# A change to a kernel

A Trainium2 kernel in Tile for eight cores. Each change is traced through the code before it is run; then its result is given, and at the end why.

## The inputs

From the reference program:

~~~python
kernel_name = 'mk_flamingo_gated_d1_seqx_r4_0173ec'
~~~

The reference program's inputs, by name, type and shape, before any split over the cores:

~~~text
x: bfloat16 [4, 512, 256]
ctx_1024: bfloat16 [4, 512, 256]
g_xattn: bfloat16 [1]
g_ffn: bfloat16 [1]
L0_xattn_Wq: bfloat16 [256, 256]
L0_xattn_bq: bfloat16 [256]
L0_xattn_Wk: bfloat16 [256, 256]
L0_xattn_bk: bfloat16 [256]
L0_xattn_Wv: bfloat16 [256, 256]
L0_xattn_bv: bfloat16 [256]
L0_xattn_Wo: bfloat16 [256, 256]
L0_xattn_bo: bfloat16 [256]
L0_ffn_w_router: bfloat16 [256, 8]
L0_ffn_fc1_w: bfloat16 [8, 256, 512]
L0_ffn_fc2_w: bfloat16 [8, 256, 256]
L0_ffn_gate_w: bfloat16 [256, 512]
L0_ffn_up_w: bfloat16 [256, 512]
L0_ffn_down_w: bfloat16 [512, 256]
~~~

## The kernel

This version passes the check below.

~~~python
from contextlib import ExitStack
from concourse import mybir
from concourse.masks import make_identity
import concourse.bass as bass
AF = mybir.ActivationFunctionType
ALU = mybir.AluOpType
AX = mybir.AxisListType
ET = mybir.EngineType
BF = mybir.dt.bfloat16
F32 = mybir.dt.float32
F32R = mybir.dt.float32r
SAFE = 280.0
def input_shard_spec():
    return {
        "x": (("core_a", "core_b"), "hbm", None),
        "ctx_1024": (("core_a", "core_b"), None, None),
    }
def kernel(tc, ins, outs):
    nc = tc.nc
    out = outs[0]
    with (
        tc.sbuf_pool(name="const", bufs=1) as cst,
        tc.sbuf_pool(name="work", bufs=2) as wk,
        tc.sbuf_pool(name="pp", bufs=8) as ppool,
        tc.psum_pool(name="ps_m", bufs=2) as ps_m,
        tc.psum_pool(name="ps_o", bufs=1) as ps_o,
        tc.psum_pool(name="ps_y", bufs=1) as ps_y,
        ExitStack() as late,
    ):
        early = ExitStack()
        ps_s = early.enter_context(tc.psum_pool(name="ps_s", bufs=2))
        x_sb = cst.tile([128, 2, 256], BF, name="x_sb")
        c_sb = cst.tile([128, 4, 256], BF, name="c_sb")
        w_sb = {n: cst.tile([128, 2, 256], BF, name=n) for n in ("Wk", "Wq", "Wv", "Wo")}
        def wload(eng, n):
            eng.dma_start(out=w_sb[n][:], in_=ins["L0_xattn_" + n][:, :].rearrange("(t p) d -> p t d", p=128))
        def wload_half(eng, n, t):
            eng.dma_start(out=w_sb[n][:, t, :], in_=ins["L0_xattn_" + n][t * 128:(t + 1) * 128, :])
        xv = ins["x"][0].rearrange("(t p) d -> t p d", p=128)
        cv = ins["ctx_1024"][0].rearrange("(t p) d -> p t d", p=128)
        rows = cst.tile([1, 4, 256], BF, name="rows")
        def row_load(i, n):
            nc.sync.dma_start(out=rows[:, i, :], in_=ins["L0_xattn_" + n][None, :])
        nc.sync.dma_start(out=x_sb[:, 0, :], in_=xv[0])
        wload_half(nc.scalar, "Wk", 0)
        nc.sync.dma_start(out=c_sb[:, 0:2, :], in_=cv[:, 0:2])
        wload_half(nc.scalar, "Wq", 0)
        nc.scalar.preload_act_table(AF.Exp)
        nc.sync.dma_start(out=c_sb[:, 2:4, :], in_=cv[:, 2:4])
        row_load(0, "bq")
        wload_half(nc.sync, "Wk", 1)
        wload_half(nc.sync, "Wq", 1)
        wload(nc.sync, "Wv")
        nc.sync.dma_start(out=x_sb[:, 1, :], in_=xv[1])
        row_load(1, "bv")
        row_load(2, "bo")
        grow = cst.tile([1, 2], BF, name="grow")
        nc.sync.dma_start(out=grow[:, 0:1], in_=ins["g_xattn"][None, :])
        nc.sync.dma_start(out=grow[:, 1:2], in_=ins["g_ffn"][None, :])
        wload(nc.sync, "Wo")
        wr = cst.tile([128, 2, 8], BF, name="wr")
        nc.sync.dma_start(out=wr[:], in_=ins["L0_ffn_w_router"][:, :].rearrange("(t p) e -> p t e", p=128))
        gate = cst.tile([128, 2, 512], BF, name="gate")
        up = cst.tile([128, 2, 512], BF, name="up")
        down = cst.tile([128, 4, 256], BF, name="down")
        fc1 = cst.tile([128, 8, 2, 512], BF, name="fc1")
        fc2 = cst.tile([128, 8, 2, 256], BF, name="fc2")
        nc.sync.dma_start(out=gate[:], in_=ins["L0_ffn_gate_w"][:, :].rearrange("(t p) e -> p t e", p=128))
        nc.sync.dma_start(out=up[:], in_=ins["L0_ffn_up_w"][:, :].rearrange("(t p) e -> p t e", p=128))
        nc.sync.dma_start(out=down[:], in_=ins["L0_ffn_down_w"][:, :].rearrange("(t p) e -> p t e", p=128))
        for e in range(0, 8, 2):
            nc.sync.dma_start(out=fc1[:, e:e + 2], in_=ins["L0_ffn_fc1_w"][e:e + 2].rearrange("e (t p) f -> p e t f", p=128))
            nc.sync.dma_start(out=fc2[:, e:e + 2], in_=ins["L0_ffn_fc2_w"][e:e + 2].rearrange("e (t p) f -> p e t f", p=128))
        warm = cst.tile([128, 512], BF, name="warm")
        nc.vector.memset(warm[:], 0.0)
        ident = cst.tile([128, 128], BF, name="ident")
        make_identity(nc, ident[:])
        mhalf = cst.tile([128, 1], F32, name="mhalf")
        nc.vector.memset(mhalf[:], -0.5)
        ones = cst.tile([1, 128], BF, name="ones")
        nc.vector.memset(ones[:], 1.0)
        c256 = cst.tile([128, 128], BF, name="c256")
        nc.vector.memset(c256[:], 1.0 / 256.0)
        vaug = cst.tile([128, 4, 16, 17], BF, name="vaug")
        nc.vector.memset(vaug[:, :, :, 16:17], 1.0)
        vaug2 = cst.tile([128, 4, 2, 2, 8, 17], BF, name="vaug2")
        pw = ps_s.tile([128, 512], F32, name="s")
        for _ in range(5):
            nc.tensor.matmul(pw[:], lhsT=warm[:, 0:128], rhs=warm[:], start=True, stop=True)
        identf = cst.tile([128, 128], F32, name="identf")
        def ln_stats(src, tag):
            st = wk.tile([128, 6], F32, name="st" + tag)
            nc.vector.bn_stats(out=st[:], in_=src)
            return ln_rest(st, tag)
        def ln_rest(st, tag):
            mv = wk.tile([128, 2], F32, name="mv" + tag)
            nc.vector.bn_aggr(out=mv[:], in_=st[:])
            rs = wk.tile([128, 1], F32, name="rs" + tag)
            ve = wk.tile([128, 1], F32, name="ve" + tag)
            nc.vector.tensor_scalar(out=ve[:], in0=mv[:, 1:2], scalar1=1e-5, scalar2=None, op0=ALU.add)
            nc.gpsimd.tensor_tensor(out=rs[:], in0=ve[:], in1=mhalf[:], op=ALU.pow)
            return mv, rs
        def ln_apply(dst, src, mv, rs):
            nc.vector.tensor_scalar(out=dst, in0=src, scalar1=mv[:, 0:1], scalar2=rs[:], op0=ALU.subtract, op1=ALU.mult)
        def transpose_w(pool, tag, dst, src):
            pt = pool.tile([128, 2, 256], BF, name=tag)
            for ib in range(2):
                for ob in range(2):
                    nc.tensor.transpose(pt[:, ib, ob * 128:(ob + 1) * 128], src[:, ob, ib * 128:(ib + 1) * 128], ident[:])
            nc.vector.tensor_copy(out=dst[:], in_=pt[:])
        def transpose_half(pool, tag, dst, src, ob):
            pt = pool.tile([128, 2, 128], BF, name=tag)
            for ib in range(2):
                nc.tensor.transpose(pt[:, ib, :], src[:, ob, ib * 128:(ib + 1) * 128], ident[:])
            nc.vector.tensor_copy(out=dst[:, :, ob * 128:(ob + 1) * 128], in_=pt[:])
        xln = cst.tile([128, 2, 256], BF, name="xln")
        wkT, wqT, wvT = [cst.tile([128, 2, 256], BF, name=n) for n in ("wkT", "wqT", "wvT")]
        woT = cst.tile([128, 2, 256], F32R, name="woT")
        woTb = cst.tile([128, 2, 256], BF, name="woTb")
        ctxT = cst.tile([128, 2, 512], BF, name="ctxT")
        kT = cst.tile([128, 2, 512], BF, name="kT")
        qn = cst.tile([128, 2, 2, 128], BF, name="qn")
        qz = cst.tile([128, 2, 2, 8, 128], BF, name="qz")
        bqc = cst.tile([128, 2], F32, name="bqc")
        cn = cst.tile([128, 2, 2, 8, 16], F32, name="cn")
        def ctx_transpose(hf, pool, tag, copy):
            pt = pool.tile([128, 2, 256], BF, name=tag)
            for ib in range(2):
                for t in range(2):
                    nc.tensor.transpose(pt[:, ib, t * 128:(t + 1) * 128], c_sb[:, 2 * hf + t, ib * 128:(ib + 1) * 128], ident[:])
            copy(out=ctxT[:, :, hf * 256:(hf + 1) * 256], in_=pt[:])
        def xtrans(t, pool, tag, copy=nc.vector.tensor_copy):
            xT = wk.tile([128, 2, 128], BF, name="xT")
            pt = pool.tile([128, 2, 128], BF, name=tag)
            for ib in range(2):
                nc.tensor.transpose(pt[:, ib, :], xln[:, t, ib * 128:(ib + 1) * 128], ident[:])
            copy(out=xT[:], in_=pt[:])
            return xT
        def kproj(b, pool, tag):
            pk = pool.tile([128, 512], F32, name=tag)
            for hf in range(2):
                for ib in range(2):
                    ks = slice(hf * 256, (hf + 1) * 256)
                    nc.tensor.matmul(pk[:, ks], lhsT=wkT[:, ib, b * 128:(b + 1) * 128], rhs=ctxT[:, ib, ks], start=ib == 0, stop=ib == 1)
            return pk
        def qproj(t, b, xT, first=False):
            pq = ps_m.tile([128, 128], F32, name="m")
            for ib in range(2):
                nc.tensor.matmul(pq[:], lhsT=wqT[:, ib, b * 128:(b + 1) * 128], rhs=xT[:, ib, :], start=ib == 0, stop=ib == 1)
            if first:
                nc.vector.scalar_tensor_tensor(
                    out=qz[:, b, t, 0:2, :], in0=pq[:].unsqueeze(1).to_broadcast([128, 2, 128]), scalar=bqc[:, b:b + 1],
                    in1=hfull[:, 0:2, :], op0=ALU.add, op1=ALU.mult)
            nc.vector.tensor_scalar(out=qn[:, b, t, :], in0=pq[:], scalar1=bqc[:, b:b + 1], scalar2=None, op0=ALU.add)
        def qmask(t, b, h, n, eng=nc.vector):
            eng.tensor_tensor(
                out=qz[:, b, t, h:h + n, :], in0=qn[:, b, t:t + 1, :].to_broadcast([128, n, 128]),
                in1=hfull[:, h:h + n, :], op=ALU.mult)
        def vproj(kb):
            pv = ps_m.tile([128, 256], F32, name="m")
            for ib in range(2):
                nc.tensor.matmul(pv[:], lhsT=ctxT[:, ib, kb * 128:(kb + 1) * 128], rhs=wvT[:, ib, :], start=ib == 0, stop=ib == 1)
            nc.vector.tensor_copy(out=vaug[:, kb, :, 0:16], in_=pv[:].rearrange("p (h s) -> p h s", s=16))
        class Att:
            def __init__(self, t):
                self.t = t
                self.p = {}
            def scores(self, i):
                b, h = i // 4, (2 * i) % 8
                s = ps_s.tile([128, 4, 256], F32, name="s")
                for kb in range(4):
                    nc.tensor.matmul(
                        s[:, kb, :], lhsT=kT[:, b, kb * 128:(kb + 1) * 128],
                        rhs=qz[:, b, self.t, h:h + 2, :].rearrange("p h q -> p (h q)"), start=True, stop=True)
                p = ppool.tile([128, 4, 2, 128], BF, name="p")
                nc.scalar.activation(out=p[:].rearrange("p k h q -> p (k h q)"), in_=s[:].rearrange("p k q -> p (k q)"), func=AF.Exp, scale=0.25)
                self.p[i] = p
            def pv(self, i):
                if i == 0:
                    self.po = (ps_y if self.t else ps_o).tile([128, 16, 17], F32, name="y" if self.t else "po")
                p = self.p.pop(i)
                for hh in range(2):
                    h = 2 * i + hh
                    for kb in range(4):
                        nc.tensor.matmul(self.po[:, h, :], lhsT=p[:, kb, hh, :], rhs=vaug[:, kb, h, :], start=kb == 0, stop=kb == 3)
            def normalise(self):
                rc = wk.tile([128, 16], F32, name="rc")
                nc.vector.reciprocal(out=rc[:], in_=self.po[:, :, 16])
                nc.vector.tensor_tensor(
                    out=cn[:, :, self.t], in0=self.po[:, :, 0:16].rearrange("p (b h) s -> p b h s", b=2),
                    in1=rc[:].rearrange("p (b h) -> p b h", b=2).unsqueeze(3).to_broadcast([128, 2, 8, 16]), op=ALU.mult)
        def safe_attention():
            cnv = cn[:].rearrange("p b t h s -> p b (t h) s")
            qzv = qz[:].rearrange("p b t h q -> p b (t h) q")
            vv = vaug2[:].rearrange("p k b t h s -> p k b (t h) s")
            for t in range(2):
                nc.vector.tensor_copy(out=vaug2[:, :, :, t], in_=vaug[:].rearrange("p k (b h) s -> p k b h s", b=2))
            for b in range(2):
                with tc.For_i(0, 16) as i:
                    vh = wk.tile([128, 4, 17], BF, name="vh")
                    nc.vector.tensor_copy(out=vh[:], in_=vv[:, :, b, bass.ds(i, 1), :].rearrange("p k a s -> p k (a s)"))
                    s = ps_m.tile([128, 512], F32, name="m")
                    nc.tensor.matmul(s[:], lhsT=qzv[:, b, bass.ds(i, 1), :].rearrange("p a q -> p (a q)"), rhs=kT[:, b, :], start=True, stop=True)
                    nm = wk.tile([128, 1], F32, name="nm")
                    nc.vector.reduce_max(out=nm[:], in_=s[:], axis=AX.X)
                    nc.vector.tensor_scalar(out=nm[:], in0=nm[:], scalar1=-0.25, scalar2=None, op0=ALU.mult)
                    p = wk.tile([128, 512], BF, name="psafe")
                    nc.scalar.activation(out=p[:], in_=s[:], func=AF.Exp, scale=0.25, bias=nm[:])
                    ptp = ps_m.tile([128, 4, 128], BF, name="m")
                    for kb in range(4):
                        nc.tensor.transpose(ptp[:, kb, :], p[:, kb * 128:(kb + 1) * 128], ident[:])
                    pT = wk.tile([128, 4, 128], BF, name="psafeT")
                    nc.vector.tensor_copy(out=pT[:], in_=ptp[:])
                    po = ps_o.tile([128, 17], F32, name="po")
                    for kb in range(4):
                        nc.tensor.matmul(po[:], lhsT=pT[:, kb, :], rhs=vh[:, kb, :], start=kb == 0, stop=kb == 3)
                    rc = wk.tile([128, 1], F32, name="rcs")
                    nc.vector.reciprocal(out=rc[:], in_=po[:, 16:17])
                    nc.vector.tensor_scalar(out=cnv[:, b, bass.ds(i, 1), :].rearrange("p a s -> p (a s)"), in0=po[:, 0:16], scalar1=rc[:], scalar2=None, op0=ALU.mult)
        tg = cst.tile([128, 2], F32, name="tg")
        borow = cst.tile([1, 256], BF, name="borow")
        wrc = cst.tile([128, 2, 8], F32, name="wrc")
        class Post:
            def __init__(self, t):
                self.t = t
                self.x1 = wk.tile([128, 256], F32, name="x1")
                self.x2T = wk.tile([128, 2, 128], BF, name="x2T")
                self.x2s = wk.tile([128, 8, 2, 128], BF, name="x2s")
                self.se = wk.tile([128, 8], BF, name="se")
            def run(self, copy):
                t, x1, x2T = self.t, self.x1, self.x2T
                ptt = (ps_o if t else ps_m).tile([128, 2, 128], F32, name="po" if t else "m")
                for ib in range(2):
                    nc.tensor.transpose(ptt[:, ib, :], cn[:, ib, t].rearrange("p h s -> p (h s)"), identf[:])
                cT = wk.tile([128, 2, 128], F32R, name="cT")
                nc.vector.tensor_copy(out=cT[:], in_=ptt[:])
                px = ps_m.tile([128, 256], F32, name="m")
                nc.tensor.matmul(px[:], lhsT=ones[:], rhs=borow[:], start=True, stop=False)
                yield
                for ib in range(2):
                    nc.tensor.matmul(px[:], lhsT=cT[:, ib, :], rhs=woT[:, ib, :], start=False, stop=ib == 1)
                nc.vector.scalar_tensor_tensor(out=x1[:], in0=px[:], scalar=tg[:, 0:1], in1=x_sb[:, t, :], op0=ALU.mult, op1=ALU.add)
                mv, rs = ln_stats(x1[:], "b")
                yield
                p1 = ps_m.tile([128, 2, 128], F32, name="m")
                for ib in range(2):
                    nc.tensor.transpose(p1[:, ib, :], x1[:, ib * 128:(ib + 1) * 128], identf[:])
                x1T = wk.tile([128, 2, 128], F32, name="x1T")
                copy(out=x1T[:], in_=p1[:])
                x2 = wk.tile([128, 256], BF, name="x2")
                ln_apply(x2[:], x1[:], mv, rs)
                yield
                pl = ps_m.tile([128, 8], F32, name="m")
                for ib in range(2):
                    nc.tensor.matmul(pl[:], lhsT=x1T[:, ib, :], rhs=wrc[:, ib, :], start=ib == 0, stop=ib == 1)
                p2 = ps_m.tile([128, 2, 128], BF, name="m")
                for ib in range(2):
                    nc.tensor.transpose(p2[:, ib, :], x2[:, ib * 128:(ib + 1) * 128], ident[:])
                nc.vector.tensor_copy(out=x2T[:], in_=p2[:])
                mx = wk.tile([128, 8], F32, name="mx")
                nc.vector.max(out=mx[:], in_=pl[:])
                df = wk.tile([128, 1], F32, name="df")
                nc.vector.tensor_scalar(out=df[:], in0=mx[:, 0:1], scalar1=mx[:, 1:2], scalar2=rs[:], op0=ALU.subtract, op1=ALU.mult)
                th = wk.tile([128, 1], F32, name="th")
                nc.scalar.activation(out=th[:], in_=df[:], func=AF.Tanh, scale=0.5)
                m1 = wk.tile([128, 8], F32, name="m1")
                nc.vector.tensor_scalar(out=m1[:], in0=pl[:], scalar1=mx[:, 0:1], scalar2=None, op0=ALU.is_ge)
                c2 = wk.tile([128, 8], F32, name="c2")
                nc.vector.tensor_scalar(out=c2[:], in0=pl[:], scalar1=mx[:, 1:2], scalar2=0.5, op0=ALU.is_ge, op1=ALU.mult)
                dd = wk.tile([128, 8], F32, name="dd")
                nc.vector.tensor_tensor(out=dd[:], in0=m1[:], in1=c2[:], op=ALU.subtract)
                nc.vector.scalar_tensor_tensor(out=self.se[:], in0=dd[:], scalar=th[:], in1=c2[:], op0=ALU.mult, op1=ALU.add)
            def spread(self, hf, copy, pool=(1, 3)):
                x2T, se = self.x2T, self.se
                sb = wk.tile([128, 4, 128], BF, name="sb")
                pe = ps_o.tile([128, 4, 128], F32, name="po")
                for q in range(4):
                    e = 4 * hf + q
                    nc.tensor.matmul(pe[:, q, :], lhsT=se[:, e:e + 1].to_broadcast([128, 128]), rhs=ident[:], start=True, stop=True)
                copy(out=sb[:], in_=pe[:])
                for q in range(4):
                    e = 4 * hf + q
                    eng = nc.gpsimd if q in pool else nc.vector
                    eng.tensor_tensor(out=self.x2s[:, e], in0=x2T[:], in1=sb[:, q:q + 1, :].to_broadcast([128, 2, 128]), op=ALU.mult)
        class Ffn:
            def __init__(self, post):
                self.post = post
                self.h = {}
            def unit(self, u):
                self.up(u, ps_f.tile([128, 512], F32, name="f")[:])
                self.silu(u)
            def up(self, u, ph):
                po = self.post
                for m in range(4):
                    for ib in range(2):
                        if u < 2:
                            w = (gate if m < 2 else up)[:, ib, u * 256 + (m % 2) * 128:u * 256 + (m % 2 + 1) * 128]
                            r = po.x2T[:, ib, :]
                        else:
                            w = fc1[:, u - 2, ib, m * 128:(m + 1) * 128]
                            r = po.x2T[:, ib, :] if m < 2 else po.x2s[:, u - 2, ib, :]
                        nc.tensor.matmul(ph[:, m * 128:(m + 1) * 128], lhsT=w, rhs=r, start=ib == 0, stop=ib == 1)
                self.h[u] = ph
            def silu(self, u):
                ph = self.h[u]
                sl = wk.tile([128, 256], BF, name="sl", bufs=6)
                nc.scalar.activation(out=sl[:], in_=ph[:, 0:256], func=AF.Silu)
                self.h[u] = (ph, sl)
            def mul(self, u):
                ph, sl = self.h[u]
                h = wk.tile([128, 2, 128], BF, name="h", bufs=12)
                nc.vector.tensor_tensor(out=h[:].rearrange("p a b -> p (a b)"), in0=ph[:, 256:512], in1=sl[:], op=ALU.mult)
                self.h[u] = h
            def fc2(self, u, c=None):
                if u == 0:
                    w = 256 if c is None else 128
                    self.y = getattr(self, "y", {})
                    self.y[c] = (ps_o if c else ps_y).tile([128, w], F32, name="po" if c else "y")
                h = self.h[u]
                for kb in range(2):
                    w = down[:, 2 * u + kb, :] if u < 2 else fc2[:, u - 2, kb, :]
                    if c is not None:
                        w = w[:, c * 128:(c + 1) * 128]
                    nc.tensor.matmul(self.y[c][:], lhsT=h[:, kb, :], rhs=w, start=u == 0 and kb == 0, stop=u == 9 and kb == 1)
            def finish(self, c=None):
                t = self.post.t
                cs = slice(0, 256) if c is None else slice(c * 128, (c + 1) * 128)
                nc.vector.scalar_tensor_tensor(
                    out=mine[t if c is None else t + c][:], in0=self.y[c][:], scalar=tg[:, 1:2], in1=self.post.x1[:, cs], op0=ALU.mult, op1=ALU.add)
        order = ExitStack()
        order.enter_context(tc.manual_schedule(engines={ET.PE, ET.Activation, ET.DVE, ET.Pool}))
        hmask = cst.tile([128, 8], F32, name="hmask")
        nc.vector.tensor_reduce(out=hmask[:], in_=ident[:].rearrange("p (h s) -> p h s", s=16), axis=AX.X, op=ALU.add)
        hfull = cst.tile([128, 8, 128], BF, name="hfull")
        nc.gpsimd.tensor_copy(out=hfull[:], in_=hmask[:].unsqueeze(2).to_broadcast([128, 8, 128]))
        mvA, rsA = ln_stats(x_sb[:, 0, :], "a")
        nc.gpsimd.tensor_copy(out=identf[:], in_=ident[:])
        transpose_half(ps_m, "m", wkT, w_sb["Wk"], 0)
        ln_apply(xln[:, 0, :], x_sb[:, 0, :], mvA, rsA)
        nc.tensor.matmul(pw[:, 0:256], lhsT=warm[:, 0:128], rhs=warm[:, 0:256], start=True, stop=True)
        ctx_transpose(0, ps_y, "y", nc.scalar.copy)
        transpose_half(ps_m, "m", wqT, w_sb["Wq"], 0)
        ctx_transpose(1, ps_o, "po", nc.vector.tensor_copy)
        xT = xtrans(0, ps_m, "m", nc.scalar.copy)
        pbq = ps_y.tile([128, 2], F32, name="y")
        for ib in range(2):
            nc.tensor.matmul(pbq[:, ib:ib + 1], lhsT=rows[:, 0, ib * 128:(ib + 1) * 128], rhs=ones[:, 0:1], start=True, stop=True)
        nc.vector.tensor_copy(out=bqc[:], in_=pbq[:])
        stB = wk.tile([128, 6], F32, name="stB")
        pk0 = kproj(0, ps_s, "s")
        for hf in range(2):
            nc.scalar.copy(out=kT[:, 0, hf * 256:(hf + 1) * 256], in_=pk0[:, hf * 256:(hf + 1) * 256])
        qproj(0, 0, xT, first=True)
        transpose_half(ps_y, "y", wkT, w_sb["Wk"], 1)
        qmask(0, 0, 2, 2)
        transpose_half(ps_m, "m", wqT, w_sb["Wq"], 1)
        qmask(0, 0, 4, 4)
        nc.vector.bn_stats(out=stB[:], in_=x_sb[:, 1, :])
        mvB, rsB = ln_rest(stB, "a")
        A, B = Att(0), Att(1)
        A.scores(0)
        A.scores(1)
        qproj(0, 1, xT)
        transpose_w(ps_m, "m", wvT, w_sb["Wv"])
        pk1 = kproj(1, ps_y, "y")
        nc.vector.tensor_copy(out=kT[:, 1, :], in_=pk1[:])
        qmask(0, 1, 0, 4)
        A.scores(2)
        vproj(0)
        ln_apply(xln[:, 1, :], x_sb[:, 1, :], mvB, rsB)
        A.scores(3)
        vproj(1)
        A.scores(4)
        vproj(2)
        qmask(0, 1, 4, 4)
        A.scores(5)
        xT = xtrans(1, ps_m, "m")
        vproj(3)
        qm = cst.tile([128, 2], F32, name="qm")
        km = cst.tile([128, 2, 2], F32, name="km")
        A.scores(6)
        A.pv(0)
        qproj(1, 0, xT)
        qmask(1, 0, 0, 4)
        qproj(1, 1, xT)
        qmask(1, 0, 4, 4, nc.gpsimd)
        qmask(1, 1, 0, 4, nc.gpsimd)
        qmask(1, 1, 4, 4, nc.gpsimd)
        A.scores(7)
        A.pv(1)
        A.pv(2)
        B.scores(0)
        A.pv(3)
        A.pv(4)
        B.scores(1)
        A.pv(5)
        A.pv(6)
        A.pv(7)
        pb = ps_m.tile([128, 4], F32, name="m")
        for ib in range(2):
            nc.tensor.matmul(pb[:, ib:ib + 1], lhsT=rows[:, 1, ib * 128:(ib + 1) * 128], rhs=ones[:, 0:1], start=True, stop=True)
        nc.tensor.matmul(pb[:, 2:4], lhsT=ones[:], rhs=grow[:], start=True, stop=True)
        bvc = cst.tile([128, 2], BF, name="bvc")
        gc = cst.tile([128, 2], F32, name="gc")
        nc.vector.tensor_copy(out=bvc[:], in_=pb[:, 0:2])
        nc.vector.tensor_copy(out=gc[:], in_=pb[:, 2:4])
        nc.scalar.activation(out=tg[:], in_=gc[:], func=AF.Tanh)
        transpose_w(ps_m, "m", woTb, w_sb["Wo"])
        nc.gpsimd.tensor_copy(out=woT[:], in_=woTb[:])
        B.scores(2)
        A.normalise()
        pbo = ps_m.tile([1, 256], F32, name="m")
        for ib in range(2):
            nc.tensor.matmul(pbo[:], lhsT=bvc[:, ib:ib + 1], rhs=woTb[:, ib, :], start=ib == 0, stop=ib == 1)
        nc.vector.tensor_tensor(out=borow[:], in0=pbo[:], in1=rows[:, 2, :], op=ALU.add)
        pwr = ps_m.tile([128, 8], F32, name="m")
        for ib in range(2):
            nc.tensor.matmul(pwr[:], lhsT=c256[:], rhs=wr[:, ib, :], start=ib == 0, stop=ib == 1)
        for ib in range(2):
            nc.vector.tensor_tensor(out=wrc[:, ib, :], in0=wr[:, ib, :], in1=pwr[:], op=ALU.subtract)
        post = [Post(0), Post(1)]
        ga = post[0].run(nc.vector.tensor_copy)
        B.scores(3)
        B.pv(0)
        next(ga)
        B.scores(4)
        next(ga)
        B.pv(1)
        B.pv(2)
        B.scores(5)
        next(ga)
        B.pv(3)
        B.scores(6)
        next(ga, None)
        B.pv(4)
        fa, fb = Ffn(post[0]), Ffn(post[1])
        B.scores(7)
        fa.up(0, ps_m.tile([128, 512], F32, name="m")[:])
        post[0].spread(0, nc.vector.tensor_copy)
        B.pv(5)
        fa.up(1, ps_m.tile([128, 512], F32, name="m")[:])
        B.pv(6)
        B.pv(7)
        B.normalise()
        post[0].spread(1, nc.vector.tensor_copy, (1, 2, 3))
        early_h = [ps_s.tile([128, 2, 512], F32, name="s") for _ in range(2)]
        gb = post[1].run(nc.scalar.copy)
        fa.silu(0)
        fa.silu(1)
        fa.mul(0)
        for u in range(2, 4):
            fa.up(u, early_h[0][:, u - 2, :])
        next(gb)
        fa.mul(1)
        fa.silu(2)
        fa.silu(3)
        fa.up(4, early_h[1][:, 0, :])
        next(gb)
        fa.mul(2)
        fa.mul(3)
        fa.up(5, early_h[1][:, 1, :])
        fa.silu(4)
        fa.silu(5)
        fa.fc2(0)
        fa.fc2(1)
        early.close()
        ps_f = late.enter_context(tc.psum_pool(name="ps_f", bufs=4, reuse_waits="tile"))
        bm = cst.tile([1, 16], F32, name="bm")
        bms = cst.tile([1, 8, 16], F32, name="bms")
        bx = cst.tile([1, 1], F32, name="bx")
        fl = cst.tile([1, 1], mybir.dt.int32, name="fl")
        qk = cst.tile([128, 2], F32, name="qk")
        def extremes(n):
            if n < 4:
                b, hf = n // 2, n % 2
                o, v = km[:, hf, b:b + 1], kT[:, b, hf * 256:(hf + 1) * 256]
            else:
                o, v = qm[:, n - 4:n - 3], qn[:, n - 4].rearrange("p t q -> p (t q)")
            nc.vector.tensor_reduce(out=o, in_=v, axis=AX.X, op=ALU.max, apply_absolute_value=True)
        def bound2():
            nc.vector.tensor_tensor(out=qk[:], in0=km[:, 0], in1=km[:, 1], op=ALU.max)
            nc.vector.tensor_tensor(out=qk[:], in0=qk[:], in1=qm[:], op=ALU.mult)
            pf = ps_m.tile([1, 2, 8], F32, name="m")
            for b in range(2):
                nc.tensor.matmul(pf[:, b, :], lhsT=qk[:, b:b + 1], rhs=hmask[:], start=True, stop=True)
            nc.vector.tensor_copy(out=bm[:], in_=pf[:].rearrange("p b h -> p (b h)"))
        def flagged():
            nc.vector.tensor_reduce(out=bx[:], in_=bms[:].rearrange("p r h -> p (r h)"), axis=AX.X, op=ALU.max)
            nc.vector.tensor_scalar(out=fl[:], in0=bx[:], scalar1=SAFE, scalar2=None, op0=ALU.is_ge)
        mine = [cst.tile([128, w], BF, name="mine%d" % i) for i, w in enumerate((256, 128, 128))]
        every = [cst.tile([128, 8, 256], BF, name="every%d" % i) for i in range(2)]
        part = [every[0][:], every[1][:, :, 0:128], every[1][:, :, 128:256]]
        ov = out.rearrange("b (h t p) d -> t p (b h) d", p=128, h=2)
        def send(cc, i):
            inc = cc.remote_dma_broadcast_einops(part[i], mine[i][:], remote_sem=cc.sems[i], repeat="R p f -> S p R f")
            cc.wait_inc(cc.sems[i], inc, acquire=[part[i]])
            if i != 1:
                nc.sync.dma_start(out=ov[min(i, 1)], in_=every[min(i, 1)][:])
        seq = [(fa, u) for u in range(10)] + [(fb, u) for u in range(10)]
        with tc.collective(replica_groups=[list(range(8))], shared_outs=[bms[:]] + [e[:] for e in every], sems=4) as cc:
            def share():
                inc = cc.remote_dma_broadcast_einops(bms[:], bm[:], remote_sem=cc.sems[3], repeat="R p f -> S p R f")
                cc.wait_inc(cc.sems[3], inc, acquire=[bms[:]])
            stages = {7: lambda: next(gb, None), 17: bound2, 18: share,
                      **{11 + n: (lambda n=n: extremes(n)) for n in range(6)},
                      8: lambda: post[1].spread(0, nc.scalar.copy), 9: lambda: post[1].spread(1, nc.scalar.copy)}
            def down_proj(i, c=0):
                f, u = seq[i]
                if f is fa:
                    f.fc2(u)
                else:
                    f.fc2(u, c)
            down_proj(2)
            for i in range(6, len(seq)):
                f, u = seq[i]
                f.unit(u)
                if i == 6:
                    next(gb)
                    fa.mul(4)
                f, u = seq[i - 1]
                f.mul(u)
                stages.get(i, lambda: None)()
                down_proj(i - 3)
                if i == 12:
                    fa.finish()
                    send(cc, 0)
            down_proj(17)
            fb.mul(9)
            for v in range(1):
                fb.fc2(v, 1)
            down_proj(18)
            for v in range(1, 6):
                fb.fc2(v, 1)
            down_proj(19)
            fb.finish(0)
            send(cc, 1)
            for v in range(6, 10):
                fb.fc2(v, 1)
            fb.finish(1)
            send(cc, 2)
            flagged()
        order.close()
        flag = nc.values_load(fl[0:1, 0:1], min_val=0, max_val=1)
        with tc.If(flag, preferred_fallthrough_block=False):
            safe_attention()
            for t in range(2):
                po = Post(t)
                for _ in po.run(nc.vector.tensor_copy):
                    pass
                for hf in range(2):
                    po.spread(hf, nc.vector.tensor_copy)
                f = Ffn(po)
                for u in range(10):
                    f.unit(u)
                    f.mul(u)
                    for c in (0, 1) if t else (None,):
                        f.fc2(u, c)
                for c in (0, 1) if t else (None,):
                    f.finish(c)
            with tc.collective(replica_groups=[list(range(8))], shared_outs=[e[:] for e in every], sems=3) as cc:
                for i in range(3):
                    send(cc, i)
~~~

## The check

Each version is built for the chip and then run in the instruction-level simulator with its race detector on. The run must end, and the outputs must be finite and agree with the reference within bounds. A version can fail by a data race, a semaphore race, a deadlock, NaN or inf, wrong values, a read of memory that it has not written, or a refusal by the build. The simulator fills memory that was never written with NaN and refuses most reads of bytes that still belong to an earlier tile. Tile gives a tile its slot at its first write; tiles of one tag take their slots in the order in which the code first writes them, while other ready work may be reordered; a deadlock over slots is found when the kernel is built.

## Change 1, to the kernel above

~~~diff
--- before.py
+++ after.py
@@ -234,12 +234,13 @@
                     nc.tensor.transpose(ptt[:, ib, :], cn[:, ib, t].rearrange("p h s -> p (h s)"), identf[:])
                 cT = wk.tile([128, 2, 128], F32R, name="cT")
                 nc.vector.tensor_copy(out=cT[:], in_=ptt[:])
+                yield
                 px = ps_m.tile([128, 256], F32, name="m")
                 nc.tensor.matmul(px[:], lhsT=ones[:], rhs=borow[:], start=True, stop=False)
-                yield
                 for ib in range(2):
                     nc.tensor.matmul(px[:], lhsT=cT[:, ib, :], rhs=woT[:, ib, :], start=False, stop=ib == 1)
                 nc.vector.scalar_tensor_tensor(out=x1[:], in0=px[:], scalar=tg[:, 0:1], in1=x_sb[:, t, :], op0=ALU.mult, op1=ALU.add)
+                yield
                 mv, rs = ln_stats(x1[:], "b")
                 yield
                 p1 = ps_m.tile([128, 2, 128], F32, name="m")
@@ -247,6 +248,7 @@
                     nc.tensor.transpose(p1[:, ib, :], x1[:, ib * 128:(ib + 1) * 128], identf[:])
                 x1T = wk.tile([128, 2, 128], F32, name="x1T")
                 copy(out=x1T[:], in_=p1[:])
+                yield
                 x2 = wk.tile([128, 256], BF, name="x2")
                 ln_apply(x2[:], x1[:], mv, rs)
                 yield
@@ -257,6 +259,7 @@
                 for ib in range(2):
                     nc.tensor.transpose(p2[:, ib, :], x2[:, ib * 128:(ib + 1) * 128], ident[:])
                 nc.vector.tensor_copy(out=x2T[:], in_=p2[:])
+                yield
                 mx = wk.tile([128, 8], F32, name="mx")
                 nc.vector.max(out=mx[:], in_=pl[:])
                 df = wk.tile([128, 1], F32, name="df")
@@ -420,18 +423,21 @@
             nc.vector.tensor_tensor(out=wrc[:, ib, :], in0=wr[:, ib, :], in1=pwr[:], op=ALU.subtract)
         post = [Post(0), Post(1)]
         ga = post[0].run(nc.vector.tensor_copy)
+        def adv(g, n=1):
+            for _ in range(n):
+                next(g, None)
         B.scores(3)
         B.pv(0)
-        next(ga)
+        adv(ga)
         B.scores(4)
-        next(ga)
+        adv(ga, 2)
         B.pv(1)
         B.pv(2)
         B.scores(5)
-        next(ga)
+        adv(ga, 2)
         B.pv(3)
         B.scores(6)
-        next(ga, None)
+        adv(ga, 2)
         B.pv(4)
         fa, fb = Ffn(post[0]), Ffn(post[1])
         B.scores(7)
@@ -442,29 +448,31 @@
         B.pv(6)
         B.pv(7)
         B.normalise()
-        post[0].spread(1, nc.vector.tensor_copy, (1, 2, 3))
-        early_h = [ps_s.tile([128, 2, 512], F32, name="s") for _ in range(2)]
-        gb = post[1].run(nc.scalar.copy)
         fa.silu(0)
         fa.silu(1)
+        post[0].spread(1, nc.scalar.copy, (0, 1, 2, 3))
+        early_h = [ps_s.tile([128, 2, 512], F32, name="s") for _ in range(2)][1]
+        gb = post[1].run(nc.scalar.copy)
+        fa.up(2, early_h[:, 0, :])
+        fa.silu(2)
         fa.mul(0)
-        for u in range(2, 4):
-            fa.up(u, early_h[0][:, u - 2, :])
-        next(gb)
+        adv(gb)
+        fa.up(3, early_h[:, 1, :])
+        fa.silu(3)
         fa.mul(1)
-        fa.silu(2)
-        fa.silu(3)
-        fa.up(4, early_h[1][:, 0, :])
-        next(gb)
         fa.mul(2)
+        adv(gb)
         fa.mul(3)
-        fa.up(5, early_h[1][:, 1, :])
-        fa.silu(4)
-        fa.silu(5)
-        fa.fc2(0)
-        fa.fc2(1)
         early.close()
         ps_f = late.enter_context(tc.psum_pool(name="ps_f", bufs=4, reuse_waits="tile"))
+        fa.unit(4)
+        adv(gb)
+        fa.fc2(0)
+        adv(gb)
+        fa.unit(5)
+        fa.mul(4)
+        fa.fc2(1)
+        adv(gb)
         bm = cst.tile([1, 16], F32, name="bm")
         bms = cst.tile([1, 8, 16], F32, name="bms")
         bx = cst.tile([1, 1], F32, name="bx")
@@ -480,6 +488,7 @@
         def bound2():
             nc.vector.tensor_tensor(out=qk[:], in0=km[:, 0], in1=km[:, 1], op=ALU.max)
             nc.vector.tensor_tensor(out=qk[:], in0=qk[:], in1=qm[:], op=ALU.mult)
+        def bound3():
             pf = ps_m.tile([1, 2, 8], F32, name="m")
             for b in range(2):
                 nc.tensor.matmul(pf[:, b, :], lhsT=qk[:, b:b + 1], rhs=hmask[:], start=True, stop=True)
@@ -501,25 +510,24 @@
             def share():
                 inc = cc.remote_dma_broadcast_einops(bms[:], bm[:], remote_sem=cc.sems[3], repeat="R p f -> S p R f")
                 cc.wait_inc(cc.sems[3], inc, acquire=[bms[:]])
-            stages = {7: lambda: next(gb, None), 17: bound2, 18: share,
-                      **{11 + n: (lambda n=n: extremes(n)) for n in range(6)},
-                      8: lambda: post[1].spread(0, nc.scalar.copy), 9: lambda: post[1].spread(1, nc.scalar.copy)}
+            stages = {6: lambda: adv(gb), 7: lambda: adv(gb),
+                      8: lambda: post[1].spread(0, nc.scalar.copy), 9: lambda: post[1].spread(1, nc.scalar.copy),
+                      **{10 + n: (lambda n=n: extremes(n)) for n in range(6)},
+                      16: bound2, 18: bound3, 19: share}
             def down_proj(i, c=0):
                 f, u = seq[i]
                 if f is fa:
                     f.fc2(u)
                 else:
                     f.fc2(u, c)
-            down_proj(2)
             for i in range(6, len(seq)):
                 f, u = seq[i]
                 f.unit(u)
                 if i == 6:
-                    next(gb)
-                    fa.mul(4)
+                    down_proj(2)
+                stages.get(i, lambda: None)()
                 f, u = seq[i - 1]
                 f.mul(u)
-                stages.get(i, lambda: None)()
                 down_proj(i - 3)
                 if i == 12:
                     fa.finish()
~~~

### Trace

1. Hunks in order.
   - `Post.run`: the yield moves above `px` (tag "m", ps_m), and yields are added after `x1`, after `x1T` and after `x2T`. That makes seven segments where four stood.
   - `adv(g, n)` is added, and `ga` is advanced 1, 2, 2, 2.
   - After `B.normalise()`: `silu(0)` and `silu(1)` move ahead of `spread(1)`, whose copy goes to ScalarE and whose four products go to GpSimd. One ps_s tile (element `[1]` of two) takes u = 2, 3, while u = 4, 5 go to ps_f after `early.close()`. `gb` is advanced in between, and `fc2(0)` and `fc2(1)` follow.
   - `bound2` is split and `bound3` holds `pf` (ps_m).
   - `stages` is renumbered and runs before `f.mul(u)`. `down_proj(2)` moves inside i == 6.

2. Generator counts. The segments are S1 (`ptt`, `cT`), S2 (`px`, `x1`), S3 (stats), S4 (`p1`, `x1T`), S5 (`x2`), S6 (`pl`, `p2`, `x2T`), S7 (`mx` to `se`).
   - `ga`: 1 + 2 + 2 + 2 = 7. S7 is traced before `Ffn(post[0])` and `fa.up(0, ...)`, so `x2T` and `se` have writers before their first reads.
   - `gb`: one `adv` after `mul(0)`, one after `mul(2)`, one after `unit(4)`, one after `fc2(0)`, one after `fc2(1)`, then stages 6 and 7. That is seven, so S7 runs at i = 7.
   - `post[1].spread(0, ...)` runs at i = 8 and the other at 9, after `se`. `fb.unit(0)` first reads `post[1].x2T` at i = 10, and `x2s[0]` is first read at i = 12. No segment is missing.

3. Can ps_m (two slots) deadlock? `fa.up(0)` and `fa.up(1)` hold both "m" slots until `mul(0)` and `mul(1)`.
   - S1 of `gb` falls between these, but for t = 1 its `ptt` is in ps_o ("po"). `px` now sits in S2, after `fa.mul(1)` and `fa.mul(2)`, so both slots have their last readers traced.
   - S4's `p1` has its reader in the same segment.
   - S6 takes `pl` and `p2`. `p2` is read in S6, while `pl` stays live until S7's `c2` at i = 7. Between them come `mul(5)`, `down_proj(3)` and `unit(7)`, none with tag "m".
   - `pf` at i = 18 finds ps_m empty. For `ga`, S6 and S7 run back to back. The slot question closes on the placement of `px`.

4. Tag "po", one slot. `pe` of `spread(0)` is freed by its VectorE copy, then `pe` of `spread(1)` by the ScalarE copy, then `ptt` of `gb` by `cT`.
   - ScalarE order: silu(0), silu(1), copy of `pe`, silu(2), silu(3).
   - TensorE order: up(1), pv(6), pv(7), `pe`, up(2), `ptt`, up(3).
   - `ptt` waits for the ScalarE copy, which needs only `pe`, earlier on TensorE. VectorE's `cT` follows `mul(0)`, which needs silu(0). Every wait points backward in these orders, so no cycle arises.

5. ScalarE may read the PSUM tile `pe` and write SBUF `sb`. GpSimd in `pool=(0, 1, 2, 3)` reads only `x2T` and `sb` and writes `x2s`, all SBUF. The Trainium skill's PSUM page bars GpSimd from PSUM, and no operand here touches it. `up(4)` and `up(5)` read `x2s[2]` and `x2s[3]`, from `spread(0)`; `x2s[4]` is first read by `unit(6)`, after `spread(1)`.

6. The ps_s pool. `early_h` is [128, 2, 512] F32, 4 KiB per partition, two banks; `[:, 0, :]` and `[:, 1, :]` are one bank each.
   - Is the other list element a hazard? It is never written, and a slot is taken at the first write, so it claims none. The written tile takes the slot freed by an exp of `B.scores`; those exps precede `silu(0)` on ScalarE.
   - Within a bank, silu(2) and mul(2) read what up(2) wrote, and likewise for u = 3. TensorE writing bank 1 while ScalarE reads bank 0 touches different banks. How the builder treats a tile with no accessors at pool close is not printed.

7. `early.close()` then ps_f in the four freed banks. All early reads (silu 2, 3 and mul 2, 3) are traced before the close. `unit(4)` writes ps_f first, and `reuse_waits="tile"` carries waits on the former users.
   - Could that wait loop? TensorE at `unit(4)` may wait for VectorE `mul(3)`. Ahead of `mul(3)` VectorE has `x1` of S2, which needs `px`, issued before `unit(4)` on TensorE. That closes it.
   - ps_f liveness: `unit(4)`, `unit(5)`, `mul(4)`, then `unit(6)`, `mul(5)`, and so on. At most two are unfinished, against four slots.

8. fc2 sequence for `fa`: 0 and 1 before the loop; at i = 6 `down_proj(2)`, then `down_proj(3)`; i = 7 gives 4; i = 12 gives 9, then `finish`. `start` is on u = 0 only and `stop` on u = 9.
   - `h` writers: mul 0–3 before the close, mul(4) after `unit(5)`, mul(5) at i = 6. Each precedes its fc2.
   - The "y" slot was B's `po`, read last by `B.normalise()`. `fb`'s "y" starts at i = 13, after `fa.finish()`.
   - `fb.mul(8)` is at i = 19, `mul(9)` after the loop, and `down_proj` 17, 18, 19 as before. `sl` (6) and `h` (12) have no more live tiles than before.

9. The bound. `extremes(0..5)` run at i = 10..15, `bound2` at 16 reads `km` and `qm` complete, `bound3` at 18 reads `qk` and writes `bm`, and `share` at 19 sends `bm` on `cc.sems[3]`. `flagged()` reads `bms` after the `acquire`. `sems[0]` is used at i = 12 and `sems[1]`, `sems[2]` after the loop, so no semaphore is shared. The printed GpSimd compute for `post[1]` ends with the spread at i = 9, ahead of the first send.

10. Work-pool lifetimes across the extra yields. `rsb` and `mvb` have two slots, one per Post. `gb`'s stay live from S3 to S7, with no third allocation before the safe branch. `x1T`, `x2`, `x1` and `cT` too have two slots, one per Post, with no third allocation before the safe branch. In the branch, `for _ in po.run(...)` exhausts all seven segments, so the new yields change nothing there.

11. Weighing: no fault was reached. The riskiest new access is `unit(4)` writing banks just left by ps_s. It closes on mul(2) and mul(3) being traced before `early.close()` and on `reuse_waits="tile"`. The unwritten ps_s tile leaves a small doubt about the build. The forecast is that the version passes.

Verdict before the run: it passes the check (chance of passing: 83 in 100).

### Result

The version passed the check.

## Why change 1 passed

A near version deadlocked:

~~~text
concourse.bass_interp.DeadlockException: Deadlock detected!
Core 0, ins I-777, BassTilePoolBoundary (release boundary of pool ps_s) from kernel.py::476 deadlocked waiting for instruction I-815, InstTensorTensor from kernel.py::315 to complete in instruction I-777
Core 0, ins I-777, BassTilePoolBoundary (release boundary of pool ps_s) from kernel.py::476 deadlocked waiting for instruction I-1829, BassTileRelease from test.py::544 to start in instruction I-777
Core 0, ins I-778, BassTilePoolBoundary (alloc boundary of pool ps_f) from kernel.py::477 deadlocked waiting for instruction I-777, BassTilePoolBoundary (release boundary of pool ps_s) from kernel.py::476 to start in instruction I-778
[cut]
~~~

From that version to this one:

~~~diff
--- before.py
+++ after.py
@@ -452,28 +452,26 @@
         fa.silu(1)
         post[0].spread(1, nc.scalar.copy, (0, 1, 2, 3))
-        early_h = [ps_s.tile([128, 2, 512], F32, name="s") for _ in range(2)]
+        early_h = [ps_s.tile([128, 2, 512], F32, name="s") for _ in range(2)][1]
         gb = post[1].run(nc.scalar.copy)
-        fa.up(2, early_h[0][:, 0, :])
+        fa.up(2, early_h[:, 0, :])
         fa.silu(2)
         fa.mul(0)
         adv(gb)
-        fa.up(3, early_h[0][:, 1, :])
+        fa.up(3, early_h[:, 1, :])
         fa.silu(3)
         fa.mul(1)
         fa.mul(2)
         adv(gb)
-        fa.up(4, early_h[1][:, 0, :])
-        fa.silu(4)
+        fa.mul(3)
+        early.close()
+        ps_f = late.enter_context(tc.psum_pool(name="ps_f", bufs=4, reuse_waits="tile"))
+        fa.unit(4)
         adv(gb)
         fa.fc2(0)
         adv(gb)
-        fa.mul(3)
-        fa.up(5, early_h[1][:, 1, :])
-        fa.silu(5)
+        fa.unit(5)
+        fa.mul(4)
         fa.fc2(1)
         adv(gb)
-        fa.mul(4)
-        early.close()
-        ps_f = late.enter_context(tc.psum_pool(name="ps_f", bufs=4, reuse_waits="tile"))
         bm = cst.tile([1, 16], F32, name="bm")
         bms = cst.tile([1, 8, 16], F32, name="bms")
~~~

The risky point is the PSUM handover: `early.close()` cannot complete until the last reader of ps_s has run, and ps_f opens behind it. The near version shows the break. There `fa.up(5, early_h[1][:, 1, :])` put u = 5 in ps_s, but `mul(5)` comes only at i = 6, after the close. Under `tc.manual_schedule` VectorE keeps code order, and at i = 6 `stages` runs before `f.mul(u)`. The sixth `adv(gb)` is the segment whose `nc.vector.tensor_copy(out=x2T[:], in_=p2[:])` needs `p2` transposes placed on TensorE behind `unit(6)`. So the release boundary waits for `mul(5)` (I-815, an `InstTensorTensor`: after the close `mul(5)` is the only reader of ps_s left), which sits behind that copy; the copy waits for TensorE, `unit(6)` for ps_f, and I-778 for I-777. The message names I-777's waits and I-778 on I-777; the rest is from the code.

Here only u = 2 and 3 use ps_s, and `fa.mul(3)` stands before `early.close()`. `unit(4)` and `unit(5)` write ps_f, so a late `mul(5)` does not hold back the boundary that opens ps_f, and `unit(6)` finds one of its four slots free.

The starting kernel also read ps_s after the close, in `mul(4)` and `mul(5)`. What protected it: VectorE work just ahead was only `ln_apply`, since the `p1` copy was `nc.scalar.copy`; nothing there needed TensorE past `unit(6)`.

On a chip. No chip run of this version is shown, and a pass in the simulator leaves that open.

The trace in hindsight. Step 7 decided it: it placed `mul(3)` before `early.close()` and checked that `x1` ahead of it needs only `px`, issued before `unit(4)`. That is the loop the near version closed through `mul(5)`.

Step 10 is false in one detail: "`gb`'s stay live from S3 to S7" holds for `rsb`, which `df` reads in S7, but `mvb` is last read by `ln_apply` in S5. The slot conclusion stands. Step 2's first read of `post[1].x2T` at i = 10 holds for the `Ffn` units only: `post[1].spread(0, ...)` already reads `x2T` at i = 8, still after S6 wrote it.

The pass settles step 6's doubt, and step 11's, about the never-written ps_s tile at pool close: it did not stop this build. Step 7's use of `reuse_waits="tile"` rested on builder behaviour that is not printed.

To carry over. When a PSUM pool is closed early and its banks reopened in a manually ordered kernel, list every reader of the old pool that comes after the close, and check that nothing ahead of it on its engine waits for work queued behind the new pool's first write.
